# A change to a kernel

A Trainium2 kernel in raw Bass. Each change is traced through the code before it is run; then its result is given, and at the end why.

## The inputs

From the reference program:

~~~python
kernel_name = 'mk_xattn_ffn_d1_seqx_r4_1ac5d1'
~~~

The reference program's inputs, by name, type and shape:

~~~text
x: float32 [8, 256, 512]
ctx_2048: float32 [8, 256, 512]
_lenS2: int32 [8]
L0_xattn_w_q: float32 [512, 512]
L0_xattn_b_q: float32 [512]
L0_xattn_w_k: float32 [512, 512]
L0_xattn_b_k: float32 [512]
L0_xattn_w_v: float32 [512, 512]
L0_xattn_b_v: float32 [512]
L0_xattn_w_k_img: float32 [512, 512]
L0_xattn_b_k_img: float32 [512]
L0_xattn_w_v_img: float32 [512, 512]
L0_xattn_b_v_img: float32 [512]
L0_xattn_w_o: float32 [512, 512]
L0_xattn_b_o: float32 [512]
L0_xattn_g_q: float32 [512]
L0_xattn_g_k: float32 [512]
L0_xattn_g_k_img: float32 [512]
L0_ffn_router_weight: float32 [8, 512]
L0_ffn_router_bias: float32 [8]
L0_ffn_gate_up_proj: float32 [8, 512, 1024]
L0_ffn_gate_up_proj_bias: float32 [8, 1024]
L0_ffn_down_proj: float32 [8, 512, 512]
L0_ffn_down_proj_bias: float32 [8, 512]
~~~

## The kernel

This version passes the check below. Parts that the changes do not touch are left out, as marked.

~~~python
from collections import defaultdict
from contextlib import ExitStack
import numpy as np
import concourse.bass as bass
from concourse import mybir
F32 = mybir.dt.float32
F32R = mybir.dt.float32r
BF16 = mybir.dt.bfloat16
U32 = mybir.dt.uint32
I32 = mybir.dt.int32
ALU = mybir.AluOpType
ACT = mybir.ActivationFunctionType
AX = mybir.AxisListType.X
B = 8
S = 256
D = 512
NH = 16
HD = 32
C = 4
# ... lines 20 to 23 left out
SCALE = 1.0 / float(np.sqrt(np.float32(HD)))
ALPHA = 1.702
LIMIT = 7.0
NT = 24
BIG = 15
# ... lines 29 to 39 left out
BI = before({"B": 1, "S": 0})
SI = before({"B": 0, "S": 1})
RI = before({"B": 2, "S": 1})
UI = before({"B": 4, "S": 2})
def rows(i):
# ... lines 45 to 48 left out
SLOT = ["SBC"[i % 3] if KIND[i] == "B" else "S" for i in range(NT)]
GROUP = 92
EX = {
    "S": {
        "turn": -29, "u0": 6, "u1": 8, "act": 35, "down0": 58, "V.xl": -31, "V.gate0": -2, "V.gate1": 18, "V.sl": 32,
        "V.w0": -25, "V.w1": -10, "V.w2": 27, "A.xh": -35, "A.sig": 12, "A.sh": 34, "A.w0": -28, "A.w1": -17,
        "A.w2": 12, "A.sc0": 68, "G.x": -83, "G.w0": -49, "G.w1": -48, "G.w2": -13, "G.add": 52,
    },
    "B": {
        "turn": -15, "u0": 34, "u1": 39, "u2": 45, "u3": 53, "down0": 92, "down1": 99, "V.xl": 11, "V.gate0": 32,
        "V.gate1": 35, "V.gate2": 40, "V.gate3": 51, "V.act0": 36, "V.act1": 41, "V.act2": 56, "V.act3": 58,
        "V.al0": 44, "V.al1": 57, "V.al2": 70, "V.al3": 72, "V.w0": 8, "V.w1": 11, "V.w2": 52, "A.xh": -4,
        "A.us0": 43, "A.us1": 44, "A.us2": 56, "A.us3": 58, "A.ah0": 47, "A.ah1": 54, "A.ah2": 68, "A.ah3": 70,
        "A.w0": -6, "A.w1": 12, "A.w2": 49, "A.sc0": 92, "A.sc1": 96, "G.x": -52, "G.w0": -30, "G.w1": -16,
        "G.w2": 23, "G.add": 88,
# ... lines 64 to 84 left out
TURNS = [use for *_, use in sorted([(step(i, "turn"), 0, r, ("x", i, r)) for i in range(NT) for r in rows(i)]
                                   + [(step(i, "act"), 1, 0, ("s", i, 0)) for i in range(NT) if KIND[i] == "S"])]
PERIOD = 100
AT = {
# ... lines 89 to 95 stand in the diff
    "V.place": 168, "V.weigh": 161, "V.base0": 188, "V.base1": 202, "A.ctx": -42, "A.xh0": -31, "A.xh1": -10,
    "A.sq_k0": -4, "A.sq_q0": 2, "A.sq_k1": 17, "A.sq_q1": 24, "A.nk0": -3, "A.nk1": 20, "A.hk0": 16, "A.hq0": 32,
    "A.hk1": 33, "A.hq1": 36, "A.v0": 37, "A.v1": 55, "A.m0": 55, "A.m1": 68, "A.m2": 93, "A.m3": 109, "A.exp0": 66,
    "A.exp1": 73, "A.exp2": 93, "A.exp3": 110, "A.oh0": 86, "A.oh1": 108, "A.oh2": 118, "A.oh3": 118, "A.r0": 138,
    "A.r1": 152, "A.gap": 166, "A.scores": 182, "G.ctx": -14, "G.xroot": -37, "G.root_k0": -13, "G.root_q0": -11,
    "G.root_k1": 5, "G.root_q1": 35, "G.ol0": 84, "G.ol1": 106, "G.ol2": 107, "G.ol3": 133, "G.root2_0": 148,
# ... lines 102 to 108 stand in the diff
FIRST = min(list(AT.values()) + list(ONCE.values()))
LAST = max(AT.values()) + PERIOD * (B - 1) + 1
# ... lines 111 to 117 stand in the diff
USES = {k: sorted((AT[n] + PERIOD * b, i, n, b) for i, n in enumerate(BANK) if BANK[n] == k and n != "fold" for b in range(B)) for k in (4, 5, 6, 7)}
USES[7] = sorted(USES[7] + [(ONCE["fold"], list(BANK).index("fold"), "fold", 0)])
LOGITS = [(n, b) for _, _, n, b in sorted((AT[n] + PERIOD * b, n[4], n, b) for n in AT if n[:4] in ("peak", "prob") for b in range(B))]
PLACE = {(n, b): i for k in USES for i, (_, _, n, b) in enumerate(USES[k])}
def count(k, engine, n):
    return sum((name in BY_ACT) == (engine == "act") for _, _, name, _ in USES[k][:n])
# ... lines 124 to 127 left out
    def wait_ge(self, semaphore, n):
        if n > self.past.get(id(semaphore), 0):
            self.engine.wait_ge(semaphore, n)
            self.past[id(semaphore)] = n
class Own:
# ... lines 133 to 136 left out
    def done(self, instruction):
        instruction.then_inc(self.semaphore, 1)
        self.n += 1
    def wait(self):
        self.program.wait_ge(self.semaphore, self.n)
def program(nc, x, ctxT, wqkvo, bias, bvT, bd3, rwT, wga, wgb, wd, cst, sel4, cm, gb2, out):
    hs = nc.dram_tensor("hs", (DUMP + 1, RW), F32, kind="Internal").ap()
    with ExitStack() as top:
        named = {}
        def S_(name):
            if name not in named:
                named[name] = top.enter_context(nc.semaphore(name))
            return named[name]
        def sb(ctx, name, shape, dt=F32, side=None):
            return ctx.enter_context(nc.sbuf_tensor(name, shape, dt, side=side))
        quad = top.enter_context(nc.psum_tensor("quad", [128, 4, 512], F32))
        bank = [quad[:, j, :] for j in range(4)] + [top.enter_context(nc.psum_tensor(f"bank{i}", [128, 512], F32))[:] for i in range(4, 8)]
        def emptied(name, b):
            k, i = BANK[name], PLACE[name, b]
            engine = "act" if name in BY_ACT else "dve"
            return S_(f"bank{k}_{engine}"), count(k, engine, i + 1)
        def bank_free(P, name, b):
            i = PLACE[name, b]
            if i:
                P.wait_ge(*emptied(*USES[BANK[name]][i - 1][2:]))
        def quad_free(P, name, b):
            i = LOGITS.index((name, b))
            if i:
                last, b0 = LOGITS[i - 1]
                P.wait_ge(S_("peak_out") if last[:4] == "peak" else S_("prob"), 4 * b0 + int(last[4]) + 1)
# ... lines 167 to 172 left out
        onef = sb(top, "onef", [128, 32])
# ... lines 174 to 181 left out
        NL = cmt[0:24, 57:58]
        NL2 = cmt[0:2, 58:59]
# ... lines 184 to 206 left out
        gr = sb(top, "gr", [128, NT, 2])
# ... lines 208 to 214 stand in the diff
        ctx = ExitStack()
        WH = [sb(ctx, f"wh{i}", [128, C * D], F32R) for i in range(3)]
# ... lines 217 to 223 left out
        hn = sb(ctx, "hn", [128, D])
# ... lines 225 to 231 stand in the diff
        st6 = sb(ctx, "st6", [128, 2, 6])
# ... lines 233 to 235 left out
        pf = [sb(ctx, f"pf{i}", [128, D]) for i in range(3)]
        sqj = [sb(ctx, f"sqj{i}", [128, D], BF16) for i in range(2)]
        ss = [sb(ctx, f"ss{i}", [128, 1]) for i in range(4)]
# ... lines 239 to 245 stand in the diff
        rec = sb(ctx, "rec", [128, S])
        of = [sb(ctx, f"of{i}", [128, S]) for i in range(2)]
        oh_ = sb(ctx, "oh", [128, C, S], F32R)
        ol_ = sb(ctx, "ol", [128, C, S], F32R)
        ms = [sb(ctx, f"ms{i}", [128, 1]) for i in range(4)]
# ... lines 251 to 257 stand in the diff
        rsB = [sb(ctx, f"rsb{i}", [128, 1]) for i in range(2)]
# ... lines 259 to 275 left out
        s3t = sb(ctx, "s3t", [24, 256], F32R)
        ctx.close()
        wraw = [pt[i][:].rearrange("p j n -> p (j n)") for i in range(2)]
        gkr = xb[1][:, 0, :]
        bvr = xb[1][:, 1, :]
# ... lines 281 to 294 stand in the diff
        raw = [sb(top, f"raw{i}", [128, DW]) for i in range(3)]
        gb = [sb(top, f"gb{i}", [128, 8]) for i in range(2)]
        xs = [sb(top, f"xs{i}", [128, 2, RW]) for i in range(2)]
        xh = [sb(top, f"xh{i}", [128, C, S], F32R) for i in range(2)]
# ... lines 299 to 317 left out
        def over_weights(P):
            P.wait_ge(S_("proj"), 6 * B)
            P.wait_ge(S_("ln_out"), 2 * B)
            P.wait_ge(S_("d_blank"), 32 * B)
        def over_attention(P):
            over_weights(P)
            P.wait_ge(S_("o_proj"), 2 * B)
        def over(P):
# ... lines 326 to 329 left out
            for t in range(2):
                P.wait_ge(S_(f"d_ob{t}"), 32 * B // 2)
# ... lines 332 to 343 stand in the diff
                    done = e.transpose(o[:, k * 128:(k + 1) * 128], src[:, k * 128:(k + 1) * 128], ident[:])
# ... lines 345 to 350 left out
            def project(b, i):
                name = UNITS[i]
                t = int(name[1])
                if name[0] == "q":
                    lh = [hth[:, c, t * 128:(t + 1) * 128] for c in range(C)]
                    ll = [htl[:, c, t * 128:(t + 1) * 128] for c in range(C)]
                    P.wait_ge(*emptied("x1", b))
                else:
                    lh = [cth[:, c * S + t * 128:c * S + (t + 1) * 128] for c in range(C)]
                    ll = [ctl[:, c * S + t * 128:c * S + (t + 1) * 128] for c in range(C)]
# ... lines 361 to 363 left out
                o = bank[BANK[name]]
                for c in range(C):
                    P.wait_ge(S_("w_lo"), C * w + c + 1)
# ... lines 367 to 380 stand in the diff
                kh, qh = (kqh[i][b % 2] for i in range(2))
                kl, ql = (kql[i][b % 2] for i in range(2))
                P.wait_ge(*emptied("hq1", b))
# ... lines 384 to 395 left out
            def probs(b, g):
                kh, qh = (kqh[i][b % 2] for i in range(2))
                kl, ql = (kql[i][b % 2] for i in range(2))
                P.wait_ge(*emptied(f"m{g}", b))
                P.wait_ge(S_("sel_set"), 1)
# ... lines 401 to 411 left out
            def values(b, g):
                v = 4 * b + g
                P.wait_ge(S_("prob"), v + 1)
                P.wait_ge(*emptied("v0", b))
# ... lines 416 to 428 stand in the diff
                P.wait_ge(S_("d_bv"), 16)
                bank_free(P, "fold", 0)
# ... lines 431 to 433 left out
            def out_project(b, t):
                lh = [oh_[:, c, t * 128:(t + 1) * 128] for c in range(C)]
                ll = [ol_[:, c, t * 128:(t + 1) * 128] for c in range(C)]
                rh = [WH[3][:, c * D:(c + 1) * D] for c in range(C)]
# ... lines 438 to 448 stand in the diff
                turn(bank[6], hr[t], 4).then_inc(S_("r_turned"), 1)
            def router(b):
                for t in range(2):
                    P.wait_ge(*emptied(f"r{t}", b))
                P.wait_ge(S_("d_rw"), 16)
                bank_free(P, "router", b)
                for t in range(2):
                    for c in range(C):
                        done = e.matmul(bank[BANK["router"]][:, t * 8:t * 8 + 8], h2t[t][:, c * 128:(c + 1) * 128],
                                        rw[:, c * NE:(c + 1) * NE], start=c == 0, stop=c == C - 1)
                done.then_inc(S_("logits"), 1)
            def rank(b):
# ... lines 461 to 470 left out
            def turn_scores(b):
                P.wait_ge(S_("score3"), b + 1)
                bank_free(P, "scores", b)
                for t in range(2):
                    done = e.transpose(bank[BANK["scores"]][0:24, t * 128:(t + 1) * 128], sc3[:, t, :, :].rearrange("p a e -> p (a e)"), ident[:])
                done.then_inc(S_("sc_turned"), 1)
            def add_bias(b, t):
# ... lines 478 to 484 stand in the diff
                        turn_norm(b, t)
                for i in range(6):
                    for b in at(s, UNITS[i]):
                        project(b, i)
                for i in range(4):
                    for b in at(s, "h" + UNITS[i]):
# ... lines 491 to 529 left out
            def bank_of_tile(i, u):
# ... lines 531 to 534 left out
                P.wait_ge(S_("prob"), 4 * B)
# ... lines 536 to 540 left out
            def gate_up(i, m):
                p = i % 2
                k = bank_of_tile(i, m)
                for h in range(2):
                    o = k[:, h * 256:(h + 1) * 256]
                    for c in range(C):
                        off = (c % 2) * 1024 + h * 512 + m * 128
                        lh = wh[p][:, c // 2, off:off + 128]
                        ll = wl[p][:, c // 2, off:off + 128]
# ... lines 550 to 553 left out
            def gates_or_ups(i, h):
                p = i % 2
                o = bank_of_tile(i, h)
                for c in range(C):
                    off = (c % 2) * 1024 + h * 512
                    rh = wh[p][:, c // 2, off:off + 512]
                    rl = wl[p][:, c // 2, off:off + 512]
# ... lines 561 to 564 left out
                P.wait_ge(S_("gbt"), 1)
                e.matmul(o, oh16[SI[i] % 2][32:48, :], gbt[:, h * 512:(h + 1) * 512], start=False, stop=True).then_inc(S_("gate_up"), 1)
# ... lines 567 to 569 left out
            def down(i, r):
                p = i % 2
                n = RI[i] + r
                lh = [ah[p][:, c, r * 128:(r + 1) * 128] for c in range(C)]
                ll = [al[p][:, c, r * 128:(r + 1) * 128] for c in range(C)]
                rh = [wh[p][:, 2, c * D:(c + 1) * D] for c in range(C)]
                rl = [wl[p][:, 2, c * D:(c + 1) * D] for c in range(C)]
# ... lines 577 to 583 left out
                three(bank[6 + n % 2], lh, ll, rh, rl).then_inc(S_("down"), 1)
# ... lines 585 to 598 left out
        def vector(e):
# ... lines 600 to 602 left out
            e.memset(onef[:], 1.0).then_inc(S_("onef_set"), 1)
            e.memset(half[:], -0.5).then_inc(S_("half_set"), 1)
            own.done(e.memset(mx[:], 0.0))
            def norm_stats(b):
# ... lines 607 to 610 left out
                own.wait()
                own.done(e.bn_aggr(mv[:, 0, :], st6[:, 0, :]))
                e.bn_aggr(mv[:, 1, :], st6[:, 1, :]).then_inc(S_("ln_var"), 1)
            def norm(b, t):
                P.wait_ge(S_("ln_root"), b + 1)
                P.wait_ge(S_("n_turned"), 2 * b + t)
                own.wait()
                e.tensor_scalar(hn[:], xt[:, t, :], mv[:, t, 0:1], rs[:, t:t + 1], ALU.subtract, ALU.mult).then_inc(S_("ln_out"), 1)
            def norm_low(b, t):
                P.wait_ge(S_("n_hi"), 2 * b + t + 1)
                e.tensor_tensor(htl[:, :, t * 128:(t + 1) * 128], bank[6].rearrange("p (c n) -> p c n", c=4),
                                hth[:, :, t * 128:(t + 1) * 128].bitcast(F32), ALU.subtract).then_inc(emptied(f"x{t}", b)[0], 1)
            def weight_low(w):
                for c in range(C):
# ... lines 625 to 640 stand in the diff
                P.wait_ge(S_("d_tri"), 16)
                e.tensor_copy(tri[:], trir).then_inc(S_("tri_set"), 1)
                P.wait_ge(S_("d_gg"), 16)
                P.wait_ge(S_("d_gk"), 16)
                e.tensor_tensor(gg[:], gg[:], gkr, ALU.mult).then_inc(S_("gg_set"), 1)
            def more_constants():
                own.done(e.tensor_copy(run[:], EBASE))
                for k, v in ((0, 128.0), (9, 0.0)):
                    own.done(e.memset(vb[:, k:k + 1], v))
# ... lines 650 to 669 stand in the diff
                    own.done(e.tensor_copy(gbt[:, h * D:(h + 1) * D], gbr[h]))
                own.wait()
                for h in range(2):
                    i = e.scalar_tensor_tensor(out=gbt[:, h * D:(h + 1) * D], in0=gbt[:, h * D:(h + 1) * D].bitcast(F32), scalar=NLG, in1=gbr[h],
                                               op0=ALU.mult, op1=ALU.add)
                    if h == 0:
                        own.done(i)
                i.then_inc(S_("gbt"), 1)
            def normalise(b, i):
                u = 4 * b + i
# ... lines 680 to 688 stand in the diff
                P.wait_ge(S_("logit"), 4 * (b - 1))
                e.tensor_tensor(kql[i % 2][b % 2][:, :, t * 128:(t + 1) * 128], bank[6].rearrange("p (c n) -> p c n", c=4),
                                kqh[i % 2][b % 2][:, :, t * 128:(t + 1) * 128].bitcast(F32), ALU.subtract
                                ).then_inc(emptied("h" + UNITS[i], b)[0], 1)
            def reduce_peak(b, g):
                n = 4 * b + g
                P.wait_ge(S_("peak"), n + 1)
                P.wait_ge(S_("m_turned"), n)
# ... lines 697 to 702 stand in the diff
                own.done(e.transpose(den[:], bank[7][:, 256:512]))
                own.wait()
                own.done(e.reciprocal(r8[:], den[:].rearrange("p (k n) -> p k n", n=32)[:, :, 0]))
                own.wait()
                own.done(e.tensor_copy(den[:].rearrange("p (k n) -> p k n", n=32), r8[:].unsqueeze(2).to_broadcast([128, 8, 32])))
                own.wait()
                own.done(e.transpose(rec[:], den[:]))
                own.wait()
                P.wait_ge(S_("o_lo"), v - 1)
                e.tensor_tensor(of[v % 2][:], bank[7][:, 0:256], rec[:], ALU.mult).then_inc(emptied(f"val{g}", b)[0], 1)
# ... lines 713 to 719 stand in the diff
                own.wait()
                P.wait_ge(S_("hr"), n - 1)
                e.bn_aggr(mvB[t][:], st6B[:]).then_inc(S_("var2"), 1)
            def norm_rows(b, t):
                n = 2 * b + t
# ... lines 725 to 731 stand in the diff
                e.tensor_scalar(hr[t][:, 0:512], xb[b % 2][:, t, :], mvB[t][:, 0:1], rsB[t][:, 0:1], ALU.subtract, ALU.mult).then_inc(S_("hr"), 1)
            def choose(b):
                P.wait_ge(S_("logits"), b + 1)
                P.wait_ge(S_("d_cm"), 16)
                e.tensor_tensor(lg[:].rearrange("p t e -> p (t e)"), bank[BANK["router"]][:, 0:16], RB, ALU.add).then_inc(emptied("router", b)[0], 1)
                P.wait_ge(*emptied("router", b))
                for t in range(2):
                    own.done(e.max(m8[:, t, :], lg[:, t, :]))
                own.wait()
# ... lines 741 to 744 left out
                own.wait()
                own.done(e.tensor_copy(ixf[:], ix[:]))
                own.wait()
                own.done(e.tensor_tensor(oht[:], IOTA, ixf[:, :, 0:2].unsqueeze(3).to_broadcast([128, 2, 2, NE]), ALU.is_equal))
                own.wait()
                P.wait_ge(S_("ranked"), b)
                e.tensor_tensor(M[:], oht[:, :, 0, :], oht[:, :, 1, :], ALU.add).then_inc(S_("picked"), 1)
            def weigh(b):
                P.wait_ge(S_("gap_exp"), b + 1)
                own.done(e.tensor_scalar(se[:], ee[:], 1.0, None, ALU.add))
                own.wait()
                own.done(e.reciprocal(wa[:], se[:]))
                own.wait()
# ... lines 758 to 760 left out
                own.wait()
                for t in range(2):
                    P.wait_ge(S_(f"d_sc{t}"), 32 * b)
                    own.done(e.tensor_copy(hr[t][:, 520:521], TOK[:, 2 * b + t:2 * b + t + 1]))
                    own.wait()
                    e.scalar_tensor_tensor(out=hr[t][:, 512:520], in0=oht[:, t, 1, :], scalar=wb[:, t:t + 1],
                                           in1=tmp8[:, t, :], op0=ALU.mult, op1=ALU.add).then_inc(S_("weighed"), 1)
# ... lines 768 to 771 left out
                own.wait()
# ... lines 773 to 778 left out
            def place(b):
                P.wait_ge(S_("ranked"), b + 1)
                own.done(e.tensor_tensor(pos[:], bank[BANK["rank"]][:, 0:16].rearrange("p (t e) -> p t e", t=2),
                                         run[:].unsqueeze(1).to_broadcast([128, 2, NE]), ALU.add))
                own.wait()
                e.tensor_tensor(run[:], bank[BANK["rank"]][:, 16:24], run[:], ALU.add).then_inc(emptied("rank", b)[0], 1)
                own.done(e.tensor_tensor(pr[:], oht[:], pos[:].unsqueeze(2).to_broadcast([128, 2, 2, NE]), ALU.mult))
                own.wait()
                own.done(e.tensor_reduce(sl[:], pr[:].rearrange("p t j e -> p (t j) e"), AX, ALU.add))
                own.wait()
# ... lines 789 to 791 left out
                P.wait_ge(*emptied("rank", b))
            def add_base(b, t):
                P.wait_ge(S_("biased"), 2 * b + t + 1)
                e.tensor_tensor(xb[b % 2][:, t, :], bank[BANK[f"bias{t}"]], xb[b % 2][:, t, :], ALU.add).then_inc(emptied(f"bias{t}", b)[0], 1)
            def chain(instruction):
                own.done(instruction)
                own.wait()
            def tiles():
                P.wait_ge(*emptied("rank", B - 1))
# ... lines 801 to 806 left out
                own.wait()
# ... lines 808 to 857 left out
            for s in range(FIRST, LAST):
# ... lines 859 to 866 stand in the diff
                    bias_table()
                if s == ONCE["V.more"]:
                    more_constants()
                for b in at(s, "V.stats"):
                    norm_stats(b)
                for t in range(2):
                    for b in at(s, f"V.hn{t}"):
# ... lines 874 to 879 stand in the diff
                for i in range(4):
                    for b in at(s, "V.l" + UNITS[i]):
                        head_low(b, i)
# ... lines 883 to 888 stand in the diff
                    for b in at(s, f"V.res{t}"):
# ... lines 890 to 906 left out
            def x_low(i):
                p = i % 2
                for r in rows(i):
                    P.wait_ge(S_("x_hi"), RI[i] + r + 1)
                    k = 4 + TURNS.index(("x", i, r)) % 2
                    e.tensor_tensor(xl[p][:, :, r * 128:(r + 1) * 128], bank[k].rearrange("p (c n) -> p c n", c=4),
                                    xh[p][:, :, r * 128:(r + 1) * 128].bitcast(F32), ALU.subtract).then_inc(S_("x_lo"), 1)
# ... lines 914 to 916 left out
                e.tensor_tensor(pw[:, 0:n, :], xs[p][:, 0:n, 512:520], ohE[:, i, :].unsqueeze(1).to_broadcast([128, n, NE]),
                                ALU.mult).then_inc(S_("pw"), 1)
# ... lines 919 to 926 left out
                e.tensor_reduce(ww[i % 3][:, 0:n], pw[:, 0:n, :], AX, ALU.add).then_inc(S_("ww"), 1)
                P.wait_ge(S_("ww"), i + 1)
            def gate(i, m):
# ... lines 930 to 935 left out
                e.tensor_scalar(ga[q][:], bank[u % 4][:, 0:256], gb[i % 2][:, m:m + 1], LIMIT, ALU.add, ALU.min).then_inc(S_("gate_in"), 1)
            def activate(n):
# ... lines 938 to 944 left out
                e.tensor_tensor(sg[q][:], up[q][:], sg[q][:], ALU.mult).then_inc(S_("glu"), 1)
# ... lines 946 to 955 left out
            def ups(i):
# ... lines 957 to 962 left out
                e.tensor_tensor(sgs[:], gus[:, 1, :], sgs[:], ALU.mult).then_inc(S_("s_act"), 1)
# ... lines 964 to 990 left out
        def scalar(e):
            P = Program(e)
            def norm_high(b, t):
                P.wait_ge(S_("n_turned"), 2 * b + t + 1)
                P.wait_ge(S_("proj"), 6 * (b - 1) + 4)
                e.activation(hth[:, :, t * 128:(t + 1) * 128], bank[6].rearrange("p (c n) -> p c n", c=4), ACT.Copy).then_inc(S_("n_hi"), 1)
            def weight_high(w):
                for c in range(C):
                    P.wait_ge(S_(f"d_w{w}" if w else f"d_w0{c}"), 16)
                    p = slice(c * D, (c + 1) * D)
                    e.activation(WH[w][:, p], wraw[w % 2][:, p], ACT.Copy).then_inc(S_("w_hi"), 1)
            def context_high(b):
                P.wait_ge(S_("d_c"), 16 * (b + 1))
# ... lines 1004 to 1019 stand in the diff
                P.wait_ge(S_("logit"), 4 * (b - 1))
                e.activation(kqh[i % 2][b % 2][:, :, t * 128:(t + 1) * 128], bank[6].rearrange("p (c n) -> p c n", c=4),
# ... lines 1022 to 1029 stand in the diff
                e.activation(nm[g % 2][:], bank[6][:, 0:256], ACT.Copy).then_inc(emptied(f"m{g}", b)[0], 1)
            def probs(b, g):
                v = 4 * b + g
                P.wait_ge(S_("logit"), v + 1)
                P.wait_ge(S_("value"), v - 1)
                P.wait_ge(S_("w_lo"), 16)
                P.wait_ge(S_("bv_wo"), 1)
                e.activation(pt[v % 2][:].rearrange("p j n -> p (j n)"), quad[:].rearrange("p j n -> p (j n)"), ACT.Exp,
                             scale=SCALE).then_inc(S_("prob"), 1)
            def out_high(b, g):
# ... lines 1040 to 1050 stand in the diff
                P.wait_ge(S_(f"d_raw{part}") if i else S_(f"d_first{part}"), 16 * max(i, 1))
                P.wait_ge(*((S_("gate_up"), UI[max(i - 1, 0)]) if part < 2 else (S_("down"), RI[max(i - 1, 0)])))
# ... lines 1053 to 1056 left out
                e.activation(wh[p][:, part, :], raw[part][:, 0:GW], ACT.Copy).then_inc(S_(f"e_hi{part}"), 1)
            for s in range(FIRST, LAST):
                for w in range(4):
                    if s == ONCE[f"A.w{w}"]:
# ... lines 1061 to 1094 left out
                for b in at(s, "A.scores"):
                    P.wait_ge(S_("sc_turned"), b + 1)
                    P.wait_ge(S_("biased"), 2 * b)
                    e.activation(s3t[:], bank[BANK["scores"]][0:24, 0:256], ACT.Copy).then_inc(emptied("scores", b)[0], 1)
            def x_high(i):
                p = i % 2
                for r in rows(i):
# ... lines 1102 to 1104 left out
                    e.activation(xh[p][:, :, r * 128:(r + 1) * 128], bank[k].rearrange("p (c n) -> p c n", c=4),
                                 ACT.Copy).then_inc(S_("x_hi"), 1)
            def up_and_sigmoid(i, m):
# ... lines 1108 to 1112 left out
                e.activation(up[q][:], bank[u % 4][:, 256:512], ACT.Identity, bias=gb[i % 2][:, 4 + m:5 + m]).then_inc(S_("up_in"), 1)
                P.wait_ge(S_("act_lo"), n - 2)
                e.activation(sg[q][:], ga[q][:], ACT.Sigmoid, scale=ALPHA).then_inc(S_("sigm"), 1)
            def act_high(n):
# ... lines 1117 to 1120 left out
                e.activation(ah[i % 2][:, m, :], sg[n % 3][:], ACT.Copy).then_inc(S_("act_hi"), 1)
            def sigmoid(i):
                P.wait_ge(S_("gate_in"), UI[i] + 1)
                P.wait_ge(S_("s_turned"), SI[i])
                e.activation(sgs[:], gus[:, 0, :], ACT.Sigmoid, scale=ALPHA).then_inc(S_("s_sigm"), 1)
            def turned_high(i):
# ... lines 1127 to 1130 left out
                e.activation(ah[p][:, :, 0:128], bank[k].rearrange("p (c n) -> p c n", c=4), ACT.Copy).then_inc(S_("s_hi"), 1)
            def scale_rows(i, r):
# ... lines 1133 to 1136 left out
                e.activation(ys[n % 2][:], bank[6 + n % 2], ACT.Copy, scale=ww[i % 3][:, r:r + 1]).then_inc(S_("scaled"), 1)
# ... lines 1138 to 1156 left out
        def gpsimd(e):
# ... lines 1158 to 1160 left out
            own.wait()
            e.memset(dump[:, 520:521], float(SKIP)).then_inc(S_("dump_set"), 1)
            P.wait_ge(S_("half_set"), 1)
            def root(dst, var, tmp, eps, exponent, sem):
                own.done(e.tensor_scalar(tmp, var, eps, None, ALU.add))
                own.wait()
                e.tensor_tensor(dst, tmp, exponent, ALU.pow).then_inc(sem, 1)
            def context_low(b):
                P.wait_ge(S_("ctx_hi"), b + 1)
                P.wait_ge(S_("proj"), 6 * b)
                e.tensor_tensor(ctl[:], cr[:], cth[:].bitcast(F32), ALU.subtract).then_inc(S_("ctx_lo"), 1)
            for s in range(FIRST, LAST):
# ... lines 1173 to 1178 left out
                for i in range(4):
# ... lines 1180 to 1186 stand in the diff
                        v = 4 * b + g
                        P.wait_ge(S_("o_hi"), v + 1)
                        P.wait_ge(S_("o_proj"), 2 * b)
                        e.tensor_tensor(ol_[:, g, :], of[v % 2][:], oh_[:, g, :].bitcast(F32), ALU.subtract).then_inc(S_("o_lo"), 1)
# ... lines 1191 to 1194 left out
                for b in at(s, "G.slots"):
# ... lines 1196 to 1198 left out
                    for t in range(2):
                        P.wait_ge(S_("hr"), 2 * b + t + 1)
                        for j in range(2):
                            n = 2 * t + j
                            e.indirect_dma_start(
                                hs, bass.IndirectOffsetOnAxis(ap=si[b % 2][:, n:n + 1], axis=0), hr[t][:], None).then_inc(S_(f"d_sc{t}"), 16)
# ... lines 1205 to 1222 left out
            def add_rows(i):
# ... lines 1224 to 1228 left out
                for r in rows(i):
                    n = RI[i] + r
                    P.wait_ge(S_("scaled"), n + 1)
                    e.indirect_dma_start(
                        out, bass.IndirectOffsetOnAxis(ap=ti[:, 2 * i + r:2 * i + r + 1], axis=0), ys[n % 2][:], None,
                        bounds_check=T - 1, oob_is_err=False, compute_op=ALU.add).then_inc(S_(f"d_add{n % 2}"), 16)
# ... lines 1235 to 1243 left out
        def sync(e):
# ... lines 1245 to 1255 left out
            def load_residual(b):
                P.wait_ge(S_(f"d_ob{b % 2}"), 32 * (b // 2))
# ... lines 1258 to 1264 stand in the diff
            for c in range(C):
# ... lines 1266 to 1278 stand in the diff
            load_x(1)
            load_weight(3)
            e.dma_start(bvr, bvT).then_inc(S_("d_bv"), 16)
            e.dma_start(bdr, bd3).then_inc(S_("d_bd"), 16)
# ... lines 1283 to 1287 left out
            for s in range(FIRST, LAST):
# ... lines 1289 to 1292 left out
                for b in at(s, "S.blank"):
                    P.wait_ge(S_("w_hi"), 4)
                    for t in range(2):
                        r0 = b * S + t * 128
                        e.dma_start(hs[0:DUMP, :].rearrange("(e n) w -> e n w", e=NE)[:, r0:r0 + 128, :].rearrange("e p w -> p e w"),
                                    WH[0][:, 0:RW].bitcast(F32).unsqueeze(1).to_broadcast([128, NE, RW])).then_inc(S_("d_blank"), 16)
# ... lines 1299 to 1305 left out
                for t in range(2):
                    for b in at(s, f"S.out{t}"):
                        P.wait_ge(*emptied(f"bias{t}", b))
                        e.dma_start(out[b * S + t * 128:b * S + (t + 1) * 128, :], xb[b % 2][:, t, :]).then_inc(S_(f"d_ob{b % 2}"), 16)
# ... lines 1310 to 1319 left out
def constants():
# ... lines 1321 to 1332 left out
    first = np.where(big, 2 * np.array(BI[:NT]), 2 * BIG + np.array(SI[:NT]) - 1)
    first[0] = -1
# ... lines 1335 to 1383 left out
~~~

## The check

Each version is built for the chip and then run in the instruction-level simulator with its race detector on. The run must end, and the outputs must be finite and agree with the reference within bounds. A version can fail by a data race, a semaphore race, a deadlock, NaN or inf, wrong values, a read of memory that it has not written, or a refusal by the build. The simulator fills memory that was never written with NaN and refuses most reads of bytes that still belong to an earlier tile. The race detector takes semaphore waits and drains, with what follows from them, as order. Queue order serves between TensorE's matmuls and transposes, except in the row-tile case below; on another engine it does not order a compute instruction's write after an earlier compute instruction's read, whatever the distance. It also counts as data races, when nothing orders them, two engines on one PSUM bank and 32-partition quadrant, reads included; two matmuls from different row tiles of one tiling mode into one bank and quadrant; and two Pool instructions in which different Q7 cores both read or both write the same 16 partitions, the cores being counted from each operand's start partition. A wait on an engine's compute instruction covers its earlier compute instructions. Most reads of SBUF or PSUM bytes last written under another tensor's name are refused, padding included.

## Change 1, to the kernel above

~~~diff
--- before.py
+++ after.py
@@ -89,7 +89,8 @@
     "x0": -25, "x1": -19, "k0": -14, "q0": -11, "k1": 4, "q1": 5, "v0": 30, "v1": 35, "hk0": -2, "hq0": 9, "hk1": 24,
     "hq1": 28, "peak0": 32, "peak1": 54, "peak2": 75, "peak3": 87, "m0": 37, "m1": 71, "m2": 82, "m3": 89, "prob0": 50,
     "prob1": 73, "prob2": 84, "prob3": 101, "val0": 55, "val1": 82, "val2": 89, "val3": 104, "o0": 122, "o1": 124,
-    "r0": 130, "r1": 134, "router": 144, "rank": 153, "scores": 175, "bias0": 183, "bias1": 189, "V.stats": -44,
+    "r0": 130, "r1": 134, "router": 144, "rank": 153, "scores": 175, "bias0": 183, "bias1": 189, "V.bk0": -8, "V.bq0": -5, "V.bk1": 10, "V.bq1": 11, "V.xb": 60, "V.sum0": 57, "V.sum1": 76, "V.sum2": 88,
+    "V.sum3": 103, "V.stats": -44,
     "V.hn0": -42, "V.hn1": -33, "V.xl0": -22, "V.xl1": -19, "V.nq0": 8, "V.nq1": 18, "V.lk0": 16, "V.lq0": 21,
     "V.lk1": 27, "V.lq1": 38, "V.max0": 51, "V.max1": 59, "V.max2": 80, "V.max3": 91, "V.div0": 72, "V.div1": 86,
     "V.div2": 94, "V.div3": 117, "V.res0": 121, "V.res1": 128, "V.row0": 143, "V.row1": 145, "V.choose": 156,
@@ -102,7 +103,7 @@
     "G.root2_1": 160, "G.slots": 166, "S.load": -67, "S.resid": 37, "S.out0": 178, "S.out1": 214, "S.blank": 64,
 }
 ONCE = {
-    "A.w0": -74, "A.w1": -6, "A.w2": 4, "A.w3": 27, "V.w0": -41, "V.rows": -3, "V.first": 2, "V.w1": -1, "V.w2": 18,
+    "A.w0": -74, "A.w1": -10, "A.w2": 4, "A.w3": 27, "V.w0": -41, "V.first": 2, "V.w1": -6, "V.w2": 18,
     "V.gates": 102, "V.more": 58, "V.w3": 48, "fold": 13, "A.e0": 796, "V.e0": 795, "A.e1": 806, "V.e1": 810,
     "A.e2": 813, "V.e2": 825, "S.e": 766,
 }
@@ -111,7 +112,7 @@
 BANK = {"x0": 6, "x1": 6, "k0": 4, "q0": 5, "k1": 4, "q1": 5, "v0": 4, "v1": 5, "hk0": 6, "hq0": 6, "hk1": 6, "hq1": 6,
         "m0": 6, "val0": 7, "m1": 6, "val1": 7, "m2": 6, "val2": 7, "m3": 6, "val3": 7, "fold": 7,
         "o0": 4, "r0": 6, "o1": 5, "r1": 6, "router": 4, "rank": 5, "scores": 4, "bias0": 5, "bias1": 4}
-BY_ACT = {"k0", "k1", "v0", "v1", "scores", "m0", "m1", "m2", "m3", "r0", "r1"}
+BY_ACT = {"v0", "v1", "scores", "m0", "m1", "m2", "m3", "r0", "r1"}
 def at(s, name):
     b, rest = divmod(s - AT[name], PERIOD)
     return (b,) if rest == 0 and 0 <= b < B else ()
@@ -208,7 +209,7 @@
         gf = sb(top, "gf", [128, NT, 2])
         Ei = sb(top, "Ei", [128, NT])
         ohE = sb(top, "ohE", [128, NT, NE])
-        br = sb(top, "br", [128, 3 * D], F32R)
+        tab = sb(top, "tab", [128, 2 * D], F32R)
         gx = sb(top, "gx", [128, 2 * NT], U32)
         wx = sb(top, "wx", [128, NT], U32)
         ba = sb(top, "ba", [128, NT])
@@ -225,7 +226,8 @@
         WH.append(sb(ctx, "wh3", [128, C * D], F32R))
         WL.append(sb(ctx, "wl3", [128, C * D], F32R))
         gg = sb(ctx, "gg", [128, D])
-        one2 = sb(ctx, "one2", [2, 128], F32R)
+        bkq = [sb(ctx, f"b{n}", [128, D]) for n in "kq"]
+        bob = sb(ctx, "bob", [128, D])
         den = sb(ctx, "den", [128, S])
         r8 = sb(ctx, "r8", [128, 8])
         sel = sb(ctx, "sel", [128, C, 128], F32R)
@@ -239,7 +241,8 @@
         sr = [sb(ctx, f"sr{i}", [128, 1]) for i in range(4)]
         kqh = [[sb(ctx, f"{n}h{i}", [128, C, S], F32R) for i in range(2)] for n in "kq"]
         kql = [[sb(ctx, f"{n}l{i}", [128, C, S], F32R) for i in range(2)] for n in "kq"]
-        vt = [sb(ctx, f"vt{i}", [128, 2 * D]) for i in range(2)]
+        vt = sb(ctx, "vt", [128, 2 * D])
+        ps = sb(ctx, "ps", [128, 4, 256])
         pt = [sb(ctx, f"pt{i}", [128, 4, 512]) for i in range(2)]
         mx = sb(ctx, "mx", [128, 2, 128])
         nm = [sb(ctx, f"nm{i}", [128, S], F32R) for i in range(2)]
@@ -251,7 +254,6 @@
         xb = [sb(ctx, f"xb{i}", [128, 2, D]) for i in range(2)]
         hr = [sb(ctx, f"hr{i}", [128, RW]) for i in range(2)]
         h2t = [sb(ctx, f"h2t{i}", [128, 512]) for i in range(2)]
-        bds = sb(ctx, "bds", [24, D], F32R)
         st6B = sb(ctx, "st6b", [128, 6])
         mvB = [sb(ctx, f"mvb{i}", [128, 2]) for i in range(2)]
         veB = [sb(ctx, f"veb{i}", [128, 1]) for i in range(2)]
@@ -281,14 +283,12 @@
         bdr = xb[0][0:24, 0, :]
         gbr = [hr[i][32:48, 0:512] for i in range(2)]
         bdh = oh_[0:24, 0:2, :].rearrange("p c n -> p (c n)")
-        brr = hr[0][0:2, 0:512]
-        brk = [pf[i][0:2, :] for i in range(2)]
-        brh = oh_[0:2, 0:4, :].rearrange("p c n -> p (c n)")
-        selr = pf[2][:]
+        selr = h2t[0][:]
         trir = xb[0][:, 1, 0:128]
         dump = hr[1][0:1, :]
         UNITS = ("k0", "q0", "k1", "q1", "v0", "v1")
-        gbt = br[32:48, 0:2 * D]
+        gbt = tab[32:48, :]
+        bds = tab[0:24, 0:D]
         W = {"k": 0, "q": 1, "v": 2, "o": 3}
         wh = [sb(top, "eh0", [128, 3, GW], F32R)]
         wl = [sb(top, "el0", [128, 3, GW], F32R)]
@@ -332,12 +332,12 @@
                 P.wait_ge(S_(f"d_sc{t}"), 32 * B)
         def tensor(e):
             P = Program(e)
-            def three(o, lh, ll, rh, rl, more=False):
+            def three(o, lh, ll, rh, rl):
                 n = len(lh)
                 for c in range(n):
                     e.matmul(o, lh[c], rh[c], start=c == 0, stop=False)
                     e.matmul(o, lh[c], rl[c], start=False, stop=False)
-                    done = e.matmul(o, ll[c], rh[c], start=False, stop=c == n - 1 and not more)
+                    done = e.matmul(o, ll[c], rh[c], start=False, stop=c == n - 1)
                 return done
             def turn(o, src, n):
                 for k in range(n):
@@ -367,14 +367,11 @@
                     rh = WH[w][:, c * D:(c + 1) * D]
                     e.matmul(o, lh[c], rh, start=c == 0, stop=False)
                     e.matmul(o, lh[c], WL[w][:, c * D:(c + 1) * D], start=False, stop=False)
-                    done = e.matmul(o, ll[c], rh, start=False, stop=c == C - 1 and w == 2)
-                if w < 2:
-                    P.wait_ge(S_("br"), 2)
-                    done = e.matmul(o, one2[:], br[0:2, w * D:(w + 1) * D], start=False, stop=True)
+                    done = e.matmul(o, ll[c], rh, start=False, stop=c == C - 1)
                 done.then_inc(S_("proj"), 1)
             def turn_head(b, i):
                 u = 4 * b + i
-                P.wait_ge(*emptied(UNITS[i], b))
+                P.wait_ge(S_("scaled_k" if i % 2 == 0 else "scaled_q"), 2 * b + i // 2 + 1)
                 bank_free(P, "h" + UNITS[i], b)
                 turn(bank[6], pf[u % 3], 4).then_inc(S_("h_turned"), 1)
             def peak(b, g):
@@ -416,13 +413,14 @@
                 P.wait_ge(*emptied("v1", b))
                 P.wait_ge(S_("onef_set"), 1)
                 bank_free(P, f"val{g}", b)
-                for half_ in range(2):
-                    for t in range(2):
-                        for j in range(4):
-                            c0 = t * D + g * 128 + 32 * j
-                            lhs = onef[:] if half_ else vt[b % 2][:, c0:c0 + 32]
-                            done = e.matmul(bank[7][32 * j:32 * j + 32, half_ * 256:half_ * 256 + 256], lhs,
-                                            pt[v % 2][:, j, t * 256:(t + 1) * 256], start=t == 0, stop=t == 1)
+                for t in range(2):
+                    for j in range(4):
+                        c0 = t * D + g * 128 + 32 * j
+                        e.matmul(bank[7][32 * j:32 * j + 32, 0:256], vt[:, c0:c0 + 32], pt[v % 2][:, j, t * 256:(t + 1) * 256],
+                                 start=t == 0, stop=t == 1)
+                P.wait_ge(S_("added"), v + 1)
+                for j in range(4):
+                    done = e.matmul(bank[7][32 * j:32 * j + 32, 256:512], onef[:], ps[:, j, :], start=True, stop=True)
                 done.then_inc(S_("value"), 1)
             def fold_bias():
                 P.wait_ge(S_("d_w3"), 16)
@@ -438,11 +436,8 @@
                 rl = [WL[3][:, c * D:(c + 1) * D] for c in range(C)]
                 P.wait_ge(S_("o_lo"), 4 * b + 4)
                 P.wait_ge(S_("w_lo"), 16)
-                P.wait_ge(S_("bo_set"), 1)
                 bank_free(P, f"o{t}", b)
-                o = bank[BANK[f"o{t}"]]
-                three(o, lh, ll, rh, rl, more=True)
-                e.matmul(o, one2[:], br[0:2, 2 * D:3 * D], start=False, stop=True).then_inc(S_("o_proj"), 1)
+                three(bank[BANK[f"o{t}"]], lh, ll, rh, rl).then_inc(S_("o_proj"), 1)
             def turn_rows(b, t):
                 P.wait_ge(S_("hr"), 2 * b + t + 1)
                 bank_free(P, f"r{t}", b)
@@ -478,7 +473,7 @@
                 P.wait_ge(*emptied("scores", b))
                 P.wait_ge(S_("bds"), 1)
                 bank_free(P, f"bias{t}", b)
-                e.matmul(bank[BANK[f"bias{t}"]], s3t[:, t * 128:(t + 1) * 128], bds[:], start=True, stop=True).then_inc(S_("biased"), 1)
+                e.matmul(bank[BANK[f"bias{t}"]], s3t[:, t * 128:(t + 1) * 128], bds, start=True, stop=True).then_inc(S_("biased"), 1)
             for s in range(FIRST, LAST):
                 for t in range(2):
                     for b in at(s, f"x{t}"):
@@ -625,16 +620,12 @@
                     P.wait_ge(S_("w_hi"), C * w + c + 1)
                     p = slice(c * D, (c + 1) * D)
                     e.tensor_tensor(WL[w][:, p], wraw[w % 2][:, p], WH[w][:, p].bitcast(F32), ALU.subtract).then_inc(S_("w_lo"), 1)
-            def bias_rows():
-                P.wait_ge(S_("d_br"), 32)
-                P.wait_ge(S_("d_cm"), 16)
-                own.done(e.memset(one2[:].bitcast(F32), 1.0))
-                for n in range(2):
-                    own.done(e.tensor_copy(brh[:, n * D:(n + 1) * D], brk[n]))
-                own.wait()
-                for n in range(2):
-                    e.scalar_tensor_tensor(out=br[0:2, n * D:(n + 1) * D], in0=brh[:, n * D:(n + 1) * D].bitcast(F32), scalar=NL2, in1=brk[n],
-                                           op0=ALU.mult, op1=ALU.add).then_inc(S_("br"), 1)
+            def add_bias(b, i):
+                u = 4 * b + i
+                P.wait_ge(S_("proj"), 6 * b + i + 1)
+                P.wait_ge(S_(f"d_b{i % 2}"), 16)
+                P.wait_ge(S_("h_turned"), u - 2)
+                e.tensor_tensor(pf[u % 3][:], bank[BANK[UNITS[i]]], bkq[i % 2][:], ALU.add).then_inc(emptied(UNITS[i], b)[0], 1)
             def first_constants():
                 P.wait_ge(S_("d_sel"), 16)
                 e.tensor_copy(sel[:].rearrange("p c n -> p (c n)"), selr).then_inc(S_("sel_set"), 1)
@@ -650,20 +641,18 @@
                 own.done(e.memset(vend[:, 9:10], 0.0))
                 own.done(e.memset(ends[:, 0:1], 0.0))
                 P.wait_ge(S_("d_bd"), 16)
-                P.wait_ge(S_("br"), 2)
                 own.done(e.tensor_copy(bdh, bdr))
                 own.wait()
-                e.scalar_tensor_tensor(out=bds[:], in0=bdh.bitcast(F32), scalar=NL, in1=bdr,
+                e.scalar_tensor_tensor(out=bds, in0=bdh.bitcast(F32), scalar=NL, in1=bdr,
                                        op0=ALU.mult, op1=ALU.add).then_inc(S_("bds"), 1)
                 P.wait_ge(S_("bv_wo"), 1)
                 P.wait_ge(S_("d_bo"), 16)
-                e.tensor_tensor(brr, bank[7][0:2, :], brr, ALU.add).then_inc(emptied("fold", 0)[0], 1)
+                e.tensor_tensor(bob[:], bank[7], bob[:], ALU.add).then_inc(emptied("fold", 0)[0], 1)
+                P.wait_ge(S_("bds"), 1)
+            def add_out_bias(b):
                 P.wait_ge(*emptied("fold", 0))
-                P.wait_ge(S_("bds"), 1)
-                own.done(e.tensor_copy(brh[:, 0:D], brr))
-                own.wait()
-                e.scalar_tensor_tensor(out=br[0:2, 2 * D:3 * D], in0=brh[:, 0:D].bitcast(F32), scalar=NL2, in1=brr,
-                                       op0=ALU.mult, op1=ALU.add).then_inc(S_("bo_set"), 1)
+                P.wait_ge(S_(f"d_xb{b % 2}"), 16 * (b // 2 + 1))
+                e.tensor_tensor(xb[b % 2][:], xb[b % 2][:], bob[:].unsqueeze(1).to_broadcast([128, 2, D]), ALU.add).then_inc(S_("xb_bias"), 1)
             def bias_table():
                 P.wait_ge(S_("d_gb"), 32)
                 for h in range(2):
@@ -680,9 +669,8 @@
                 P.wait_ge(S_("root"), u + 1)
                 P.wait_ge(S_("gg_set"), 1)
                 P.wait_ge(S_("sel_set"), 1)
-                P.wait_ge(S_("h_turned"), u - 2)
-                e.scalar_tensor_tensor(out=pf[u % 3][:], in0=bank[BANK[UNITS[i]]], scalar=sr[i][:, 0:1], in1=gg[:],
-                                       op0=ALU.mult, op1=ALU.mult).then_inc(emptied(UNITS[i], b)[0], 1)
+                e.scalar_tensor_tensor(out=pf[u % 3][:], in0=pf[u % 3][:], scalar=sr[i][:, 0:1], in1=gg[:],
+                                       op0=ALU.mult, op1=ALU.mult).then_inc(S_("scaled_q"), 1)
             def head_low(b, i):
                 t = i // 2
                 P.wait_ge(S_("h_hi"), 4 * b + i + 1)
@@ -697,6 +685,11 @@
                 P.wait_ge(S_("dve_own"), 1)
                 e.tensor_reduce(mx[:].rearrange("p t (j k) -> p j t k", k=32)[:, :, :, g], quad[:].rearrange("p j (t n) -> p j t n", t=2),
                                 AX, ALU.max, negate=True).then_inc(S_("peak_out"), 1)
+            def add_keys(b, g):
+                v = 4 * b + g
+                P.wait_ge(S_("prob"), v + 1)
+                P.wait_ge(S_("value"), v)
+                e.tensor_tensor(ps[:], pt[v % 2][:, :, 0:256], pt[v % 2][:, :, 256:512], ALU.add).then_inc(S_("added"), 1)
             def divide(b, g):
                 v = 4 * b + g
                 P.wait_ge(S_("value"), v + 1)
@@ -713,7 +706,7 @@
             def residual(b, t):
                 n = 2 * b + t
                 P.wait_ge(S_("o_proj"), n + 1)
-                P.wait_ge(S_(f"d_xb{b % 2}"), 16 * (b // 2 + 1))
+                P.wait_ge(S_("xb_bias"), b + 1)
                 e.tensor_tensor(xb[b % 2][:, t, :], bank[BANK[f"o{t}"]], xb[b % 2][:, t, :], ALU.add).then_inc(emptied(f"o{t}", b)[0], 1)
                 P.wait_ge(*emptied(f"o{t}", b))
                 own.done(e.bn_stats(st6B[:], xb[b % 2][:, t, :]))
@@ -725,7 +718,6 @@
                 P.wait_ge(S_("root2"), n + 1)
                 P.wait_ge(S_("var2"), n + 1)
                 P.wait_ge(S_(f"d_sc{t}"), 32 * b)
-                P.wait_ge(S_("bo_set"), 1)
                 own.wait()
                 P.wait_ge(S_("gbt"), 1)
                 P.wait_ge(S_("d_dump"), 16)
@@ -859,8 +851,6 @@
                 for w in range(4):
                     if s == ONCE[f"V.w{w}"]:
                         weight_low(w)
-                if s == ONCE["V.rows"]:
-                    bias_rows()
                 if s == ONCE["V.first"]:
                     first_constants()
                 if s == ONCE["V.gates"]:
@@ -874,6 +864,11 @@
                         norm(b, t)
                     for b in at(s, f"V.xl{t}"):
                         norm_low(b, t)
+                for b in at(s, "V.xb"):
+                    add_out_bias(b)
+                for i in range(4):
+                    for b in at(s, "V.b" + UNITS[i]):
+                        add_bias(b, i)
                 for i in (1, 3):
                     for b in at(s, "V.n" + UNITS[i]):
                         normalise(b, i)
@@ -883,6 +878,8 @@
                 for g in range(4):
                     for b in at(s, f"V.max{g}"):
                         reduce_peak(b, g)
+                    for b in at(s, f"V.sum{g}"):
+                        add_keys(b, g)
                     for b in at(s, f"V.div{g}"):
                         divide(b, g)
                 for t in range(2):
@@ -1004,16 +1001,14 @@
                 P.wait_ge(S_("proj"), 6 * b)
                 e.activation(cth[:], cr[:], ACT.Copy).then_inc(S_("ctx_hi"), 1)
             def square(b, i):
-                P.wait_ge(S_("proj"), 6 * b + i + 1)
+                P.wait_ge(*emptied(UNITS[i], b))
                 P.wait_ge(S_("root"), 4 * (b - 1) + i + 1)
                 P.wait_ge(S_("squared"), 4 * b + i - 1)
-                e.activation(sqj[i % 2][:], bank[BANK[UNITS[i]]], ACT.Square, scale=float(1.0 / np.sqrt(D)), accum_out=ss[i][:]).then_inc(S_("squared"), 1)
+                e.activation(sqj[i % 2][:], pf[(4 * b + i) % 3][:], ACT.Square, scale=float(1.0 / np.sqrt(D)), accum_out=ss[i][:]).then_inc(S_("squared"), 1)
             def normalise(b, i):
                 u = 4 * b + i
                 P.wait_ge(S_("root"), u + 1)
-                P.wait_ge(S_("sel_set"), 1)
-                P.wait_ge(S_("h_turned"), u - 2)
-                e.activation(pf[u % 3][:], bank[BANK[UNITS[i]]], ACT.Copy, scale=sr[i][:, 0:1]).then_inc(emptied(UNITS[i], b)[0], 1)
+                e.activation(pf[u % 3][:], pf[u % 3][:], ACT.Copy, scale=sr[i][:, 0:1]).then_inc(S_("scaled_k"), 1)
             def head_high(b, i):
                 t = i // 2
                 P.wait_ge(S_("h_turned"), 4 * b + i + 1)
@@ -1022,8 +1017,8 @@
                              ACT.Copy).then_inc(S_("h_hi"), 1)
             def value_copy(b, t):
                 P.wait_ge(S_("proj"), 6 * b + 5 + t)
-                P.wait_ge(S_("value"), 4 * (b - 1))
-                e.activation(vt[b % 2][:, t * D:(t + 1) * D], bank[BANK[f"v{t}"]], ACT.Copy).then_inc(emptied(f"v{t}", b)[0], 1)
+                P.wait_ge(S_("value"), 4 * b)
+                e.activation(vt[:, t * D:(t + 1) * D], bank[BANK[f"v{t}"]], ACT.Copy).then_inc(emptied(f"v{t}", b)[0], 1)
             def max_copy(b, g):
                 P.wait_ge(S_("m_turned"), 4 * b + g + 1)
                 P.wait_ge(S_("logit"), 4 * b + g - 1)
@@ -1040,11 +1035,12 @@
                 v = 4 * b + g
                 P.wait_ge(*emptied(f"val{g}", b))
                 P.wait_ge(S_("o_proj"), 2 * b)
-                P.wait_ge(S_("bo_set"), 1)
+                P.wait_ge(S_("bds"), 1)
                 e.activation(oh_[:, g, :], of[v % 2][:], ACT.Copy).then_inc(S_("o_hi"), 1)
             def row_copy(b, t):
                 P.wait_ge(S_("r_turned"), 2 * b + t + 1)
                 P.wait_ge(S_("logits"), b)
+                P.wait_ge(S_("sel_set"), 1)
                 e.activation(h2t[t][:], bank[6], ACT.Copy).then_inc(emptied(f"r{t}", b)[0], 1)
             def split_high(i, part):
                 p = i % 2
@@ -1180,7 +1176,7 @@
                     for b in at(s, "G.root_" + UNITS[i]):
                         u = 4 * b + i
                         P.wait_ge(S_("squared"), u + 1)
-                        P.wait_ge(*emptied(UNITS[i], b - 1) if b else (S_("squared"), 0))
+                        P.wait_ge(S_("scaled_k" if i % 2 == 0 else "scaled_q"), 2 * (b - 1) + i // 2 + 1)
                         root(sr[i][:], ss[i][:], ms[i][:], RMS_EPS, half[:, 0:1], S_("root"))
                 for g in range(4):
                     for b in at(s, f"G.ol{g}"):
@@ -1258,7 +1254,7 @@
                 P.wait_ge(S_("bds"), 1)
                 P.wait_ge(S_("tri_set"), 1)
                 P.wait_ge(S_("gg_set"), 1)
-                P.wait_ge(S_("bo_set"), 1)
+                P.wait_ge(*emptied("fold", 0))
                 e.dma_start(xb[b % 2][:], x[b * S:(b + 1) * S, :].rearrange("(t p) d -> p t d", p=128)).then_inc(S_(f"d_xb{b % 2}"), 16)
             load_x(0)
             load_context(0)
@@ -1266,13 +1262,13 @@
                 e.dma_start(wraw[0][:, c * D:(c + 1) * D], wqkvo[0, :, c * D:(c + 1) * D]).then_inc(S_(f"d_w0{c}"), 16)
             e.dma_start(ident[:], cst[0]).then_inc(S_("d_ident"), 16)
             e.dma_start(cmt[:], cm).then_inc(S_("d_cm"), 16)
-            for n in range(2):
-                e.dma_start(brk[n], bias[1 - n, 0:2, :]).then_inc(S_("d_br"), 16)
+            e.dma_start(bkq[0][:], bias[1]).then_inc(S_("d_b0"), 16)
             load_weight(1)
+            e.dma_start(bkq[1][:], bias[0]).then_inc(S_("d_b1"), 16)
             e.dma_start(selr, sel4).then_inc(S_("d_sel"), 16)
             e.dma_start(gg[:], bias[2]).then_inc(S_("d_gg"), 16)
             e.dma_start(gkr, bias[3]).then_inc(S_("d_gk"), 16)
-            e.dma_start(brr, bias[4, 0:2, :]).then_inc(S_("d_bo"), 16)
+            e.dma_start(bob[:], bias[4]).then_inc(S_("d_bo"), 16)
             e.dma_start(trir, cst[1]).then_inc(S_("d_tri"), 16)
             load_weight(2)
             load_context(1)
~~~

### Trace

1. Hunks in order.
 - AT gains V.bk0/bq0/bk1/bq1 at -8/-5/10/11, V.xb at 60 and V.sum0..3 at 57/76/88/103.
 - ONCE moves A.w1 to -10 and V.w1 to -6, and drops V.rows.
 - BY_ACT loses k0 and k1, so these count on `bank4_dve`.
 - `br` becomes `tab` (4 KiB). New `bkq`, `bob` and `ps`. `vt` is single. `one2` and the separate `bds` go.
 - `selr` moves to `h2t[0]`; `brr`, `brk` and `brh` go; `gbt` and `bds` become slices of `tab`.
 - PE: the one2 matmuls go. turn_head waits on `scaled_k`/`scaled_q`. values sums over `ps` after `added`.
 - DVE: `bias_rows` is removed; `add_bias`, `add_out_bias` and `add_keys` are added; `more_constants` folds into `bob`.
 - ACT: square and normalise use `pf`; the value_copy, out_high and row_copy waits change.
 - Pool: the root wait changes. Sync: `load_residual` and the bias loads change.

2. Do the bank counts still match DVE order? Steady bank 4 uses by PE step: k0' 86, k1' 104, o0 122, v0' 130 (act), router 144, scores 175 (act), k0'' 186, bias1 189, k1'' 204. DVE steps: 92, 110, 121, 156, 192, 202, 210. The order is the same. Bank 5: q0' 89, q1' 105, o1 124, v1' 135 (act), rank 153, bias0 183, q0'' 189. DVE: 95, 111, 128, 168, 188, 195. Equal again.

3. `pf` traffic. add_bias(u) waits `h_turned` ≥ u-2, which is the turn of u-3, the previous holder of pf[u%3]. For u=0 the wait is nil; for u=3 it is 1; for u=31 it is 29. square waits `emptied(UNITS[i], b)`, Pool root waits `squared` ≥ u+1, and both normalises wait `root` ≥ u+1. The in-place rewrite therefore follows the square's read. turn_head waits scaled 2b+i//2+1, giving 1, 2 for b=0 and 15, 16 for b=7. Root's wait at b=0 is -1 or 0 and is skipped; at b=1, i=2 it is 2, which protects `sr[2]`.

4. Are bias values and shapes right? The old `brk[n]` came from bias[1-n], so k used bias[1]; `bkq[0]` loads bias[1] and `bkq[1]` bias[0]. `gg` already takes bias[2] as [128, D], so the full rows exist in shape. `bob` reads all 128 rows of bank 7. The fold matmuls are in left-out lines; `bvr` is 512 columns wide for four chunks, consistent with 128 output rows but not proof.

5. `ps` and single `vt`. add_keys(v) waits `prob` v+1 and `value` v, so the previous reader of `ps` is done. PE waits `added` v+1. ACT rewrites pt[v%2] after `value` ≥ v-1, which implies `added` v-1. value_copy waits `value` 4b: 0, 4, 28. The column-half groups have start=True per quadrant, and the first half is complete before the second clears the bits, so no partial sum is lost.

6. Could DVE block? sum0 (57) waits exp0, fed by PE prob0 (50), ahead of val0 (55). val0 needs fold emptied from V.more (58), after sum0 but not needed by it. sum1 (76) needs value 1 and prob 2; PE prob1 is at 73. sum2 (88) needs exp2, which needs PE prob2 (84) and m2 (82), with max2 (80) and xl1 (81) earlier on DVE. sum3 (103) needs prob3 (101), behind hk0' (98). hk0' needs A.nk0' (97), root_k0' and bk0' (92), plus A.m3 (109), none of them behind sum3. nq1' (118) needs root_q1', then ol3, then oh3, then div3 (117), earlier on DVE. No cycle shows.

7. V.xb (60) waits `d_xb`. `load_residual(0)` waits bds, tri_set, gg_set and fold, all issued by DVE at or before 58. For b=2 the d_ob wait needs base1(0) at 202, before DVE 260. `bob` is rewritten once, and add_out_bias waits `emptied("fold", 0)`. residual waits `xb_bias` b+1.

8. Aliases. `selr` in h2t[0] is read before `sel_set`, and row_copy waits for it. `bdh` in `oh_` is protected by out_high's wait on `bds`. `hr[0]` no longer holds brr, so dropping `bo_set` in norm_rows leaves nothing open there. `tab` rows 0..23 and 32..47 are disjoint. Expert buffers laid over `bkq` or `bob` would follow `o_proj`, whose chain covers the last add_bias and add_out_bias. Tensor totals cannot be formed from the printed lines; visible net growth is about 1.5 KiB.

9. Which waits left with `bias_rows`? It held `P.wait_ge(S_("d_br"), 32)` and `P.wait_ge(S_("d_cm"), 16)`, at DVE step -3. d_br's data is gone, but d_cm guards `cmt`, loaded by `e.dma_start(cmt[:], cm).then_inc(S_("d_cm"), 16)`. `more_constants` (58) still executes `scalar=NL` in the bds instruction, with `NL = cmt[0:24, 57:58]`. It also opens with `tensor_copy(run[:], EBASE)`, whose definition is left out.
 Does another wait cover this? Besides `own.wait()`, its printed waits are d_bd, bv_wo, d_bo and bds. Before 58, first_constants waits d_sel, d_tri, d_gg and d_gk. add_bias waits proj, d_b0/d_b1 and h_turned. weight_low waits w_hi; reduce_peak and add_keys wait peak, m_turned, prob and value. The only printed DVE wait on d_cm is in `choose` at 156, afterwards.

10. Could another load's completion stand in? The cmt load is issued on the sync queue ahead of d_b0, d_bd and d_bo. The Trainium skill's DMA page says two DMAs through the same engine or queue are not ordered, and that the ordering available is the full completion semaphore. Nothing printed on PE, ACT or Pool waits on d_cm, so no transitive edge is seen. Left-out lines (600-602, 607-610, Pool and sync starts) could hold one, yet the removed function needed its own. The DVE read of NL therefore has no order after the DMA write.

11. Weighing: the schedule, bank counts, `pf`, `ps` and `vt` close. The cmt read does not, and it is unordered on every schedule. By simulated time the data has probably landed, so wrong values or NaN are less likely than a detector report. The forecast is a data race on `cmt` between its load and the constants at V.more.

Verdict before the run: it fails with a data race (chance of passing: 10 in 100).

### Result

The version passed the check.

## Why change 1 passed

A near version deadlocked:

~~~text
DeadlockException: Deadlock detected!
simulate(): machine quiescent with 53 timeline(s) still parked — deadlock:
  core 0 I-10947: parked on SemWait { wait: SyncWait { sync_type: semaphore, id: 220, ant_name: Some("squared"), wait_mode: sem_ge_imm, wait_value: Some(2), wait_reg: None }, receive_overhead_ns: 35 }
[cut]
~~~

From that version to this one:

~~~diff
--- before.py
+++ after.py
@@ -52,5 +52,5 @@
     "S": {
         "turn": -29, "u0": 6, "u1": 8, "act": 35, "down0": 58, "V.xl": -31, "V.gate0": -2, "V.gate1": 18, "V.sl": 32,
-        "V.w0": -25, "V.w1": -6, "V.w2": 27, "A.xh": -35, "A.sig": 12, "A.sh": 34, "A.w0": -28, "A.w1": -10,
+        "V.w0": -25, "V.w1": -10, "V.w2": 27, "A.xh": -35, "A.sig": 12, "A.sh": 34, "A.w0": -28, "A.w1": -17,
         "A.w2": 12, "A.sc0": 68, "G.x": -83, "G.w0": -49, "G.w1": -48, "G.w2": -13, "G.add": 52,
     },
@@ -104,5 +104,5 @@
 }
 ONCE = {
-    "A.w0": -74, "A.w1": -6, "A.w2": 4, "A.w3": 27, "V.w0": -41, "V.first": 2, "V.w1": -1, "V.w2": 18,
+    "A.w0": -74, "A.w1": -10, "A.w2": 4, "A.w3": 27, "V.w0": -41, "V.first": 2, "V.w1": -6, "V.w2": 18,
     "V.gates": 102, "V.more": 58, "V.w3": 48, "fold": 13, "A.e0": 796, "V.e0": 795, "A.e1": 806, "V.e1": 810,
     "A.e2": 813, "V.e2": 825, "S.e": 766,
~~~

The fragile place is the start-up order on VectorE. Before the change, its first need for q0's projection was the normalise at `"V.nq0": 8`. Now `add_bias(0, 1)` runs at `"V.bq0": -5` and waits for `proj` ≥ 2. PE raises that only after q0's matmuls pass `P.wait_ge(S_("w_lo"), C * w + c + 1)` with w = 1, values 5 to 8. Those increments come from `weight_low(1)` on the same VectorE stream.

The near version had `"V.w1": -1`, behind -5: VectorE waited on PE and PE on a later VectorE instruction. `square(0, 1)` then never gets `emptied("q0", 0)`, and `squared` stays at 1. The message's wait for `squared` ≥ 2 is likely Pool's root for q0, u = 1; it is downstream of the cycle.

`"V.w1": -6` closes it, since the weights precede the bias add. The split on ScalarE at `"A.w1": -10` feeds it and stands before `"A.sq_k0": -4`. At -6 it also preceded that square, so the A.w1 move does not break the printed cycle; moving V.w1 alone is not run. The rule, that an in-order stream cannot pass a blocked wait, comes from the code. The EX edit concerns the later expert phase.

On a chip. No chip run of this version is shown, and a pass in the simulator leaves that open.

The trace in hindsight. The forecast was wrong. Step 10 went wrong: "The DVE read of NL therefore has no order after the DMA write." It took the page's caution about dependent DMAs and skipped what the same page says of completion: the increment is a strongly ordered write that lands after every earlier write from that SDMA engine. `cmt` is loaded just before `bkq[0]`, and VectorE's `P.wait_ge(S_(f"d_b{i % 2}"), 16)` first runs at -8, long before 58. `bkq[0]` has 128 partitions and so uses 16 engines; the shape of `cmt` is left out, but whichever of those engines its load used, that full count likely covers it too. The check's line that a wait on an engine's compute instruction covers its earlier compute instructions says nothing of DMAs. Which order the detector used, no run shows. Step 9 listed d_b0 and step 10 set it aside without this test, and step 11's "it is unordered on every schedule" repeats the error.

Step 6 searched for a deadlock only from step 57 on. It never ran the prologue, where V.bq0 at -5 must follow V.w1 at -6.

To carry over. When a change makes an engine wait earlier for another engine's result, run the prologue and check that everything that result needs from the first engine is issued before the new wait. Before calling a removed DMA wait a race, check whether a full-count wait on a later DMA of the same queue covers all the engines the earlier load used.
